# A change to a kernel

A Trainium2 kernel in raw Bass. Each change is traced through the code before it is run; then its result is given, and at the end why.

## The inputs

From the reference program:

~~~python
kernel_name = 'mk_macaron_d1_jaxref_r8_247ae2'
_drawn_inputs = setup_inputs
def setup_inputs(seed: int=0):
    np.random.seed(seed)
    _w = jnp.asarray
    def _L0_attn_setup():
        import jax, jax.numpy as jnp
        import numpy as np
        N_HEAD = 16
        def _phi(x):
            return jax.nn.silu(x) + 1.0
        key = jax.random.key(seed)
        ks = jax.random.split(key, 8)
        B, T, D = (8, 512, 128)
        s = 0.02
        return {'x': jax.random.normal(ks[0], (B, T, D), jnp.float32), 'Wq': jax.random.normal(ks[1], (D, D), jnp.float32) * s, 'bq': jax.random.normal(ks[2], (D,), jnp.float32) * s, 'Wk': jax.random.normal(ks[3], (D, D), jnp.float32) * s, 'Wv': jax.random.normal(ks[4], (D, D), jnp.float32) * s, 'bv': jax.random.normal(ks[5], (D,), jnp.float32) * s, 'Wo': jax.random.normal(ks[6], (D, D), jnp.float32) * s, 'bo': jax.random.normal(ks[7], (D,), jnp.float32) * s}
    _L0_attn_in = _L0_attn_setup()
    def _L0_ffn_setup():
        import jax, jax.numpy as jnp
        import numpy as np
        B, S, H = (2, 256, 128)
        E_ROUTED = 8
        TOP_K = 2
        I = 256
        key = jax.random.key(seed)
        ks = jax.random.split(key, 9)
        s = 0.02
        return {'x': jax.random.normal(ks[0], (B, S, H), dtype=jnp.float32), 'shared_gate': jax.random.normal(ks[1], (I, H), dtype=jnp.float32) * s, 'shared_up': jax.random.normal(ks[2], (I, H), dtype=jnp.float32) * s, 'shared_down': jax.random.normal(ks[3], (H, I), dtype=jnp.float32) * s, 'gate_w': jax.random.normal(ks[4], (E_ROUTED, H, I), dtype=jnp.float32) * s, 'up_w': jax.random.normal(ks[5], (E_ROUTED, H, I), dtype=jnp.float32) * s, 'down_w': jax.random.normal(ks[6], (E_ROUTED, I, H), dtype=jnp.float32) * s, 'router_w': jax.random.normal(ks[7], (E_ROUTED, H), dtype=jnp.float32) * s, 'routing_bias': jnp.zeros((E_ROUTED,), dtype=jnp.float32)}
    _L0_ffn_in = _L0_ffn_setup()
    _d = {'L0_attn_x': _L0_attn_in['x'], 'L0_attn_Wq': _L0_attn_in['Wq'], 'L0_attn_bq': _L0_attn_in['bq'], 'L0_attn_Wk': _L0_attn_in['Wk'], 'L0_attn_Wv': _L0_attn_in['Wv'], 'L0_attn_bv': _L0_attn_in['bv'], 'L0_attn_Wo': _L0_attn_in['Wo'], 'L0_attn_bo': _L0_attn_in['bo'], 'L0_ffn_shared_gate': _L0_ffn_in['shared_gate'], 'L0_ffn_shared_up': _L0_ffn_in['shared_up'], 'L0_ffn_shared_down': _L0_ffn_in['shared_down'], 'L0_ffn_gate_w': _L0_ffn_in['gate_w'], 'L0_ffn_up_w': _L0_ffn_in['up_w'], 'L0_ffn_down_w': _L0_ffn_in['down_w'], 'L0_ffn_router_w': _L0_ffn_in['router_w'], 'L0_ffn_routing_bias': _L0_ffn_in['routing_bias']}
    _x0 = _d['L0_attn_x']
    _d['L0_attn_x'] = jax.random.normal(jax.random.fold_in(jax.random.key(seed), 1), (32, 256, 128), dtype=_x0.dtype)
    del _x0
    return _d
def setup_inputs(seed=0):
    import zlib
    import numpy as np
    out = dict(_drawn_inputs(seed))
    spreads = {'L0_ffn_routing_bias': (0.0, 0.8)}
    factors = {'L0_attn_bq': 22.833,
     'L0_attn_bo': 8.0,
     'L0_ffn_shared_gate': 8.0,
     'L0_ffn_shared_up': 8.0,
     'L0_ffn_shared_down': 8.0,
     'L0_ffn_gate_w': 8.0,
     'L0_ffn_up_w': 8.0,
     'L0_ffn_down_w': 8.0,
     'L0_ffn_router_w': 8.0}
    for name, (base, spread) in spreads.items():
        noise = np.random.default_rng([zlib.crc32(name.encode()), seed]).standard_normal(out[name].shape)
        drawn = base * np.exp(spread * noise) if base else spread * noise
        out[name] = jnp.asarray(drawn.astype(out[name].dtype))
    for name, factor in factors.items():
        out[name] = (out[name] * factor).astype(out[name].dtype)
    return out
~~~

## The kernel

This version passes the check below. Parts that the changes do not touch are left out, as marked.

~~~python
from contextlib import ExitStack
import concourse.bass as bass
from concourse import mybir
F32 = mybir.dt.float32
F32R = mybir.dt.float32r
BF16 = mybir.dt.bfloat16
I32 = mybir.dt.int32
ALU = mybir.AluOpType
ACT = mybir.ActivationFunctionType
AX_X = mybir.AxisListType.X
P = 128
SUB = 4
# ... lines 13 to 18 left out
INNER = 256
HALVES = INNER // P
WIDE = 2 * INNER + HALVES * P
# ... lines 22 to 31 left out
XT_RING = 4
SEND_TO_RING = 4
TILES = 16
BATCHES = (((0,), (1,)) + tuple((t, t + 1) for t in range(2, TILES, 2)),
           tuple((t,) for t in range(TILES)))
MOST = max(len(b) for b in BATCHES[0]) * SUB
BATCH_OF = [[b for b, ts in enumerate(bs) for _ in ts] for bs in BATCHES]
FFN, ATTN = "ffn", "attention"
# ... lines 40 to 43 left out
def norm_calls():
    calls = [[(FFN, 0, t) for t in ts] for ts in ((0,), (1,), (2, 3), (4, 5), (6, 7, 8, 9), (10, 11, 12, 13), (14, 15))]
    calls += [[(ATTN, 1, t) for t in range(t0, t0 + 4)] for t0 in range(0, 12, 4)]
    for t in range(TILES):
        calls.append([(FFN, 1, t)])
# ... lines 49 to 54 left out
TRANSPOSED = [(FFN, 0, t) for t in range(TILES)] + [
    item for i in TURNS for item in ((ATTN, 1, i + 2), (FFN, 1, i - LAG_T)) if 0 <= item[2] < TILES]
TR = {item: m for m, item in enumerate(TRANSPOSED)}
ROUTE_STEPS = 26
LOGITS_READ, MASK_STEP, SAFE_STEP, RECIP_STEP, RANKS_READ = 2, 14, 17, 18, 20
NORM_STEPS, POWER_STEPS = 10, 2
POWER_AFTER = 4
STEPS_OF = [POWER_STEPS if items[0][:2] == (FFN, 1) else NORM_STEPS for items in NORMS]
# ... lines 63 to 69 left out
FIRST_STEPS, TABLE_STEPS = 19, 36
# ... lines 71 to 75 left out
def macaron(nc, x_in, w_experts, router_wT, routing_bias, w_attn, bq, bv, bo, out):
    tokens = x_in.shape[0]
    tiles = TILES
# ... lines 79 to 88 left out
    with ExitStack() as ctx:
# ... lines 90 to 104 left out
        w_dn = sb("w_dn", [P, EXPERTS, HALVES, P])
# ... lines 106 to 124 left out
        before = sb("before", [P, P], BF16)
# ... lines 126 to 146 left out
        xT_hi = ring(XT_RING, "xT_hi", [P, TT], F32R)
        xT_lo = ring(XT_RING, "xT_lo", [P, TT], F32R)
# ... lines 149 to 168 left out
        mask = {n: sb(f"mask{n}", [P, n * SUB + 1, ROUTED], BF16) for n in sorted({len(b) for bs in BATCHES for b in bs})}
# ... lines 170 to 217 left out
        memsets, consts_ready, counted, pad_ready = sem("memsets"), sem("consts_ready"), sem("counted"), sem("pad_ready")
# ... lines 219 to 258 left out
        def xT_of(item):
# ... lines 260 to 262 left out
            return xT_hi[t % XT_RING], xT_lo[t % XT_RING]
# ... lines 264 to 274 left out
        def batch_no(f, b):
            return f * len(BATCHES[0]) + b
# ... lines 277 to 282 left out
        def last_slot(f, t):
            full = PICKS * TT // ROWS
            last_tile = BATCHES[f][BATCH_OF[f][t]][-1]
# ... lines 286 to 300 left out
        def halves(a):
            return a.rearrange("p (c n) -> p c n", c=HALVES)
        block = ctx.enter_context(nc.Block())
        @block.sync
        def _(sp):
# ... lines 306 to 347 left out
            for f in range(2):
# ... lines 349 to 353 left out
                sp.wait_ge(table_step, f * TABLE_STEPS + FIRST_STEPS + 1)
# ... lines 355 to 381 left out
        def _(pool):
# ... lines 383 to 392 left out
            pool.affine_select(out=ident[:], in_=ident[:], compare_op=ALU.not_equal, fill=1.0, base=0,
                               pattern=[[-1, P]], channel_multiplier=1).then_inc(consts_ready, 1)
# ... lines 395 to 400 left out
            pool.affine_select(out=before[:], in_=before[:], compare_op=ALU.is_ge, fill=0.0, base=-1,
                               pattern=[[1, P]], channel_multiplier=-1).then_inc(consts_ready, 1)
# ... lines 403 to 406 left out
            pool.affine_select(out=heads, in_=heads, compare_op=ALU.is_ge, fill=0.0, base=HEAD - 1,
                               pattern=[[HEAD, HEADS], [0, HEAD]], channel_multiplier=-1).then_inc(consts_ready, 1)
            def deviation(t):
                q = NORM_OF[(FFN, 1, t)][0]
                pool.wait_ge(norm_step, STEPS_BEFORE[q] + 1)
                for kind, f, s in NORMS[q - 2]:
                    if kind == FFN:
                        pool.wait_ge(send_xn_done, f * tiles + s + 1)
                pool.tensor_tensor(rstd[q % 2][:, 0:SUB], var[:], neg_half[:], ALU.pow).then_inc(rstd_done, 1)
            def ffn_tile(f, t):
                b = BATCH_OF[f][t]
                i = t - BATCHES[f][b][0]
                pool.wait_ge(route_step, (batch_no(f, b) + 1) * ROUTE_STEPS)
# ... lines 420 to 435 left out
                    pool.indirect_dma_start(
                        y_rows, bass.IndirectOffsetOnAxis(ap=y_to[k][:, j:j + 1], axis=0),
                        y_out[f][k][:, j, :], None).then_inc(y_sent[k], 16)
            for f in range(2):
                if f == 1:
                    for t in range(LAG_G):
                        deviation(t)
                for t in range(tiles):
                    ffn_tile(f, t)
                for s in range(slots):
                    slot_tile(f, s)
        @block.scalar
        def _(act):
            def split_high(e):
                act.wait_ge(w_loaded[e % 2], (e // 2 + 1) * 16)
                act.activation(w_gu[:, e, 0, :], w_raw[e % 2][:], ACT.Copy).then_inc(split_hi, 1)
            def high(item):
                kind, f, t = item
                act.wait_ge(xT_psum, TR[item] + 1)
                if kind == ATTN:
                    wait_count(act, proj_psum, 3 * (t - 1))
                elif f * tiles + t >= XT_RING:
                    act.wait_ge(gu_psum, 2 * (f * tiles + t - XT_RING) + 2)
                act.activation(xT_of(item)[0][:], tr_bank[:], ACT.Copy).then_inc(xT_hi_done, 1)
            def normalise(t):
                item = (ATTN, 1, t)
                act.wait_ge(norm_step, normalised_after(item))
                wait_count(act, xT_psum, TR[(ATTN, 1, t - 2)] + 1 if t > 1 else 0)
                for j in range(SUB):
                    bias, scale = norm_of(item, j)
                    last = act.activation(xn[t % 2][:, j, :], x_sub(t, j), ACT.Identity, bias=bias, scale=scale)
                last.then_inc(xn_done, 1)
            def silu(n, c):
                act.wait_ge(gu_psum, 2 * n + c + 1)
                wait_count(act, h_done, 2 * n + c - 1)
                act.activation(silu_g[c][:], g_bank[c if n < tiles else 0][:], ACT.Silu).then_inc(silu_done, 1)
            def send_normalised(f, t):
                item = (FFN, f, t)
                act.wait_ge(norm_step, normalised_after(item))
                wait_count(act, sent[ring_of(f, t)], sent_count(f, t - SEND_RING))
                for j in range(SUB):
                    bias, scale = norm_of(item, j)
                    last = act.activation(send[ring_of(f, t)][:, 0, j, 0:P], x_sub(t, j), ACT.Identity, bias=bias,
                                          scale=scale)
                last.then_inc(send_xn_done, 1)
            def send_second(f, t):
                k = ring_of(f, t)
                act.wait_ge(send_xn_done, f * tiles + t + 1)
                act.activation(send[k][:, 1, :, 0:P], send[k][:, 0, :, 0:P], ACT.Copy).then_inc(send_copied, 1)
            def route_silu(f, b):
                n = len(BATCHES[f][b]) * SUB
                act.wait_ge(route_step, batch_no(f, b) * ROUTE_STEPS + SAFE_STEP)
                act.activation(score_silu[:, :, 0:n], score_safe[:, :, 0:n], ACT.Silu).then_inc(score_silu_done, 1)
            def normalise_tile(f, t):
                send_normalised(f, t)
                send_second(f, t)
            def dispatch():
                f = 0
                normalise_tile(f, 0)
# ... lines 495 to 514 stand in the diff
                        if t == tiles - 3:
                            act.wait_ge(attn_loaded, 64)
                            act.activation(attn_hi[:], attn_raw[:, 0:3 * P], ACT.Copy).then_inc(split_hi, 1)
# ... lines 518 to 525 stand in the diff
                    act.wait_ge(tables_loaded, tables_count(f, s))
                e = act.value_load(w_table[0:1, s:s + 1], min_val=1, max_val=ROUTED)
                wait_count(act, slot_u_psum, n - 1)
                act.activation(slot_gu[n % 2][:].rearrange("p a n -> p (a n)"),
                               w_gu[:, bass.ds(e, 1)].rearrange("p e a n -> p (e a n)").bitcast(F32),
                               ACT.Copy).then_inc(slot_gu_done, 1)
            def slot_high(f, s):
                n = slot_of(f, s)
                act.wait_ge(slot_xT_psum, n + 1)
                wait_count(act, slot_u_psum, n - 1)
                act.activation(xT_hi[n % 2][:, 0:ROWS], slot_tr[n % 2][:, 0:ROWS], ACT.Copy).then_inc(slot_hi_done, 1)
            def slot_silu(f, s):
                n = slot_of(f, s)
                act.wait_ge(slot_g_psum, n + 1)
                wait_count(act, slot_h_done, n - 1)
                if s == 0:
                    act.wait_ge(h_done, 2 * (f + 1) * tiles)
                act.activation(silu_g[n % 2][:], g_bank[n % 2][:], ACT.Silu).then_inc(slot_silu_done, 1)
            def slot_stage(f):
                act.wait_ge(split_lo, split_expert(ROUTED))
                slot_weights(f, 0)
                slot_high(f, 0)
                for s in range(slots):
                    if s + 1 < slots:
                        slot_high(f, s + 1)
                        slot_weights(f, s + 1)
                    slot_silu(f, s)
            def k_silu(t, h_):
                act.wait_ge(proj_psum, 3 * t + h_ + 1)
                if h_ == 0:
                    wait_count(act, kv_psum, t - 1)
                act.activation(phi_k[t % 2][:, 2 * h_:2 * h_ + 2, :],
                               proj_bank[(3 * t + h_) % 2][:].rearrange("p (j n) -> p j n", j=2)[:, :, 0:P],
                               ACT.Silu, scale=SCALE).then_inc(k_silu_done, 1)
            def k_plus(t):
                act.wait_ge(k_silu_done, 2 * t + 2)
                k_all = phi_k[t % 2].rearrange("p s d -> p (s d)")
                act.activation(k_all, k_all, ACT.Identity, bias=ones[:, 0:1]).then_inc(phi_k_done, 1)
            def q_silu(t):
                act.wait_ge(proj_psum, 3 * t + 3)
                wait_count(act, att_psum, t - 1)
                if t == 0:
                    act.wait_ge(bq_ready, 1)
                act.activation(phi_q[t % 2][:], proj_bank[(3 * t + 2) % 2][:], ACT.Silu, bias=bq_scaled[:, 0:1],
                               scale=SCALE).then_inc(q_silu_done, 1)
            def q_plus(t):
                act.wait_ge(q_silu_done, t + 1)
                act.activation(phi_q[t % 2][:], phi_q[t % 2][:], ACT.Identity, bias=ones[:, 0:1]).then_inc(phi_q_done, 1)
            def kvo_out(t):
                act.wait_ge(kvo_psum, t + 1)
                wait_count(act, att_psum, t)
                act.activation(kvo_sb[:].rearrange("p b d -> p (b d)"), kvo_bank, ACT.Copy).then_inc(kvo_done, 1)
            def middle():
                normalise(0)
                normalise(1)
                for i in TURNS:
                    attn, proj, g, tr = 0 <= i < tiles, 0 <= i + 1 < tiles, 0 <= i - LAG_G < tiles, 0 <= i - LAG_T < tiles
                    if tr:
                        send_normalised(1, i - LAG_T)
                    if i + 2 < tiles:
                        high((ATTN, 1, i + 2))
                    if proj:
                        k_silu(i + 1, 0)
                    if g:
                        route_silu(1, i - LAG_G)
                    if g:
                        silu(tiles + i - LAG_G, 0)
                    if attn:
                        kvo_out(i)
                    if tr:
                        high((FFN, 1, i - LAG_T))
# ... lines 597 to 601 left out
                    if g:
                        silu(tiles + i - LAG_G, 1)
# ... lines 604 to 614 left out
        def _(pe):
# ... lines 616 to 619 left out
            def transpose_x(item):
                kind, f, t = item
                if kind == ATTN:
                    pe.wait_ge(xn_done, t + 1)
                    rows_ = xn[t % 2]
                else:
                    pe.wait_ge(send_xn_done, f * tiles + t + 1)
                    rows_ = send[ring_of(f, t)][:, 0, :, 0:P]
                wait_count(pe, xT_lo_done, TR[item])
                for j in range(SUB):
                    last = pe.transpose(tr_bank[:, j * P:(j + 1) * P], rows_[:, j, :], ident[:])
                last.then_inc(xT_psum, 1)
            def router(f, t):
                b = BATCH_OF[f][t]
                i = (t - BATCHES[f][b][0]) * SUB
                pe.wait_ge(xT_lo_done, TR[(FFN, f, t)] + 1)
                if i == 0 and batch_no(f, b) > 0:
                    pe.wait_ge(route_step, (batch_no(f, b) - 1) * ROUTE_STEPS + (RANKS_READ if f else LOGITS_READ))
                for j in range(SUB):
                    s = slice(j * P, (j + 1) * P)
                    logits = route_bank[:, 2 * (i + j) * ROUTED:2 * (i + j + 1) * ROUTED]
                    pe.matmul(logits, xT_hi[t % XT_RING][:, s], router_parts[:], start=True, stop=False)
                    last = pe.matmul(logits, xT_lo[t % XT_RING][:, s], router_parts[:], start=False, stop=True)
                if t == BATCHES[f][b][-1]:
                    last.then_inc(logits_psum, 1)
            def ranks(f, b):
                n = len(BATCHES[f][b]) * SUB
                mask_ = mask[len(BATCHES[f][b])]
                pe.wait_ge(route_step, batch_no(f, b) * ROUTE_STEPS + MASK_STEP)
                out_ap = ranks_at[f][:, 0:(n + 1) * ROUTED]
                pe.matmul(out_ap, before[:], mask_[:].rearrange("p s e -> p (s e)"), start=True, stop=False)
                for j in range(n):
                    last = pe.matmul(out_ap[:, (j + 1) * ROUTED:].rearrange("p (s e) -> p s e", e=ROUTED), all_ones[:],
                                     mask_[:, j, :].unsqueeze(1).to_broadcast([P, n - j, ROUTED]),
                                     start=False, stop=(j == n - 1))
                last.then_inc(ranks_psum, 1)
            def gate_up(n, c, par):
                k = c if n < tiles else 0
                wait_count(pe, h_done, 2 * n + c - (1 if n < tiles else 0))
                w = w_gu[:, 0]
                xs = (xT_hi[par][:], xT_lo[par][:])
                g, u = slice(c * P, (c + 1) * P), slice(INNER + c * P, INNER + (c + 1) * P)
                three(g_bank[k][:], (w[:, 0, g], w[:, 1, g]), xs)
                three(u_bank[k][:], (w[:, 0, u], w[:, 1, u]), xs).then_inc(gu_psum, 1)
            def down_shared(f, t):
                n = f * tiles + t
                if n == 0:
                    pe.wait_ge(down_loaded, 16)
                pe.wait_ge(h_done, 2 * n + 2)
                wait_count(pe, shared_added, n)
                if f == 1:
                    pe.wait_ge(x_attended, min(t + LAG_G + 2, tiles))
                for j in range(SUB):
                    s = slice(j * P, (j + 1) * P)
                    for c in range(HALVES):
                        last = pe.matmul(shared_bank[:, s], h[t % 2][c][:, s], w_dn[:, 0, c, :], start=(c == 0),
                                         stop=(c == HALVES - 1))
                last.then_inc(shared_psum, 1)
            def gate_up_tile(f, t):
                for c in range(HALVES):
                    gate_up(f * tiles + t, c, t % XT_RING)
            def dispatch():
                f = 0
# ... lines 683 to 709 stand in the diff
            def slot_transpose(f, s):
                n = slot_of(f, s)
                pe.wait_ge(rows_loaded[n % ROW_RING], rows_count(n))
                wait_count(pe, slot_lo_done, n - 1)
                for j in range(JS):
                    last = pe.transpose(slot_tr[n % 2][:, j * P:(j + 1) * P], rows[f][n % ROW_RING][:, j, 0:P], ident[:])
                last.then_inc(slot_xT_psum, 1)
            def slot_gate_up(f, s):
                n = slot_of(f, s)
                par = n % 2
                pe.wait_ge(slot_lo_done, n + 1)
                pe.wait_ge(slot_gu_done, n + 1)
                wait_count(pe, slot_h_done, n - 1)
                w = slot_gu[par]
                xs = (xT_hi[par][:, 0:ROWS], xT_lo[par][:, 0:ROWS])
                for bank_, base, signal in ((g_bank[par], 0, slot_g_psum), (u_bank[par], INNER, slot_u_psum)):
                    for c in range(HALVES):
                        i = slice(base + c * P, base + (c + 1) * P)
                        last = three(bank_[:, c * ROWS:(c + 1) * ROWS], (w[:, 0, i], w[:, 1, i]), xs)
                    last.then_inc(signal, 1)
            def slot_down(f, s):
                n = slot_of(f, s)
                par = n % 2
                e = pe.value_load(w_table[0:1, s:s + 1], min_val=1, max_val=ROUTED)
                pe.wait_ge(slot_h_done, n + 1)
                wait_count(pe, y_out_done, n - 1)
                if s == 0:
                    pe.wait_ge(shared_added, (f + 1) * tiles)
                for j in range(JS):
                    for c in range(HALVES):
                        last = pe.matmul(y_bank[par][:, j * P:(j + 1) * P],
                                         h[par][0][:, c * ROWS + j * P:c * ROWS + (j + 1) * P],
                                         w_dn[:, bass.ds(e, 1), c, :].rearrange("p e n -> p (e n)"),
                                         start=(c == 0), stop=(c == HALVES - 1))
                last.then_inc(slot_y_psum, 1)
            def slot_stage(f):
                pe.wait_ge(route_step, batch_no(f + 1, 0) * ROUTE_STEPS)
                slot_transpose(f, 0)
                down_shared(f, tiles - 1)
                for s in range(slots):
                    if s + 1 < slots:
                        slot_transpose(f, s + 1)
                    slot_gate_up(f, s)
                    if s > 0:
                        slot_down(f, s - 1)
                slot_down(f, slots - 1)
            def project(t, h_):
                hi, lo = xT_of((ATTN, 1, t))
                if h_ == 0:
                    pe.wait_ge(xT_lo_done, TR[(ATTN, 1, t)] + 1)
                    wait_count(pe, v_done, 2 * t)
                else:
                    wait_count(pe, q_silu_done, t)
                for j in range(2):
                    s = slice((2 * h_ + j) * P, (2 * h_ + j + 1) * P)
                    last = three(proj_bank[(3 * t + h_) % 2][:, j * 2 * P:(j + 1) * 2 * P], (hi[:, s], lo[:, s]),
                                 (attn_hi[:, P:3 * P], attn_lo[:, P:3 * P]))
                last.then_inc(proj_psum, 1)
            def query(t):
# ... lines 769 to 798 left out
            def middle():
                for i in TURNS:
# ... lines 801 to 809 left out
                    if g:
                        ranks(1, i - LAG_G)
                    if g:
                        gate_up(tiles + i - LAG_G, 0, (i - LAG_G) % XT_RING)
                    if attn:
                        times_wo(i)
                    if tr:
                        transpose_x((FFN, 1, i - LAG_T))
# ... lines 818 to 821 left out
                    if tr:
                        router(1, i - LAG_T)
                    if proj:
                        query(i + 1)
                    if g:
                        gate_up(tiles + i - LAG_G, 1, (i - LAG_G) % XT_RING)
                    if 0 <= i - LAG_G - 1 < tiles - 1:
                        down_shared(1, i - LAG_G - 1)
            pe.wait_ge(consts_ready, 1)
# ... lines 831 to 836 left out
        def _(dve):
            stats_made = [0]
            stats_at = {}
            def norm_stats(item):
                kind, f, t = item
                q, i = NORM_OF[item]
                if kind == FFN and f == 0 and t in x_waits:
                    dve.wait_ge(*x_waits[t])
                if kind == FFN and f == 1:
# ... lines 846 to 856 left out
            def normaliser(q, first, last):
# ... lines 858 to 864 left out
                for step in range(first, last):
# ... lines 866 to 882 left out
                    if step == 8:
                        for kind, f, t in NORMS[q - 2] if q > 1 else ():
                            if kind == FFN:
# ... lines 886 to 891 left out
            def variance(t):
                q = NORM_OF[(FFN, 1, t)][0]
                dve.wait_ge(stats_done, stats_at[(FFN, 1, t)])
                wait_count(dve, rstd_done, t)
                dve.tensor_scalar(var[:], stats[q % 2][:, 0:SUB, 2], 1.0 / P, EPS, ALU.mult, ALU.add).then_inc(norm_step, 1)
            def shift_rows(t):
                q = NORM_OF[(FFN, 1, t)][0]
                dve.wait_ge(rstd_done, t + 1)
                for kind, f, s in NORMS[q - 2]:
                    if kind == FFN:
# ... lines 902 to 908 left out
            def low(item):
                hi, lo = xT_of(item)
                dve.wait_ge(xT_hi_done, TR[item] + 1)
                dve.tensor_tensor(lo[:], tr_bank[:], hi[:].bitcast(F32), ALU.subtract).then_inc(xT_lo_done, 1)
            def multiply(n, c):
                dve.wait_ge(silu_done, 2 * n + c + 1)
                wait_count(dve, shared_psum, n - 1)
                dve.tensor_tensor(h[n % 2][c][:], silu_g[c][:], u_bank[c if n < tiles else 0][:],
                                  ALU.mult).then_inc(h_done, 1)
            def add_shared(f, t):
                dve.wait_ge(shared_psum, f * tiles + t + 1)
                dve.scalar_tensor_tensor(out=x_tile(t), in0=shared_bank[:], scalar=0.5, in1=x_tile(t), op0=ALU.mult,
                                         op1=ALU.add).then_inc(shared_added, 1)
# ... lines 922 to 925 left out
            def route(f, b, first, last):
                ts = BATCHES[f][b]
                n = len(ts) * SUB
                base = batch_no(f, b) * ROUTE_STEPS
# ... lines 930 to 943 left out
                for step in range(first, last):
# ... lines 945 to 967 left out
                    if step == 13:
                        op = dve.tensor_tensor(mask[len(ts)][:, 0:n, :], pick[:, 0, 0:n], pick[:, 1, 0:n], ALU.add)
# ... lines 970 to 988 left out
                    if step == 21:
                        for t in BATCHES[f][b - SEND_TO_RING] if b >= SEND_TO_RING else ():
# ... lines 991 to 999 left out
                    if step == 25:
                        op = dve.scalar_tensor_tensor(
                            out=number_weight[:, :, ts[0] * SUB:ts[0] * SUB + n, 1], in0=picks(prob), scalar=0.5,
                            in1=inv_total[:, 0:n].unsqueeze(1).to_broadcast([P, PICKS, n]), op0=ALU.mult, op1=ALU.mult)
                    op.then_inc(route_step, 1)
            def row_tails(f, b):
                dve.wait_ge(route_step, (batch_no(f, b) + 1) * ROUTE_STEPS)
                for t in BATCHES[f][b]:
                    wait_count(dve, sent[ring_of(f, t)], sent_count(f, t - SEND_RING))
                    dve.tensor_copy(send[ring_of(f, t)][:, :, :, NUMBER:NUMBER + 2], number_weight[:, :, t * SUB:(t + 1) * SUB, :]
                                    ).then_inc(row_tail_done, 1)
            def slot_table(f, first, last):
                early = BATCH_OF[f][COUNTED - 1] + 1
                for n in range(first, last):
                    whole = n >= FIRST_STEPS
                    k = n - FIRST_STEPS if whole else n
                    nb = len(BATCHES[f]) if whole else early
# ... lines 1017 to 1022 left out
                    if n == 0:
                        dve.wait_ge(route_step, batch_no(f, early) * ROUTE_STEPS)
                    elif n == FIRST_STEPS:
                        dve.wait_ge(route_step, batch_no(f + 1, 0) * ROUTE_STEPS)
# ... lines 1027 to 1044 left out
                        op = dve.tensor_tensor(grid(blocks[:, 0:width]), grid(blocks[:, 0:width]),
                                               limit.unsqueeze(1).to_broadcast([P, nb + 1, ROUTED]), ALU.max if whole else ALU.min)
                    if k == 5:
                        op = dve.tensor_tensor(opened[:, 1:width], blocks[:, 1:width], blocks[:, 0:width - 1], ALU.add)
                    if k == 6:
                        op = dve.tensor_tensor(partly[:, 3:width], opened[:, 3:width], opened[:, 1:width - 2], ALU.add)
                    if k == 7:
                        op = dve.tensor_tensor(opened[:, 7:width], partly[:, 7:width], partly[:, 3:width - 4], ALU.add)
                    if k == 8:
                        if n == 8 and f == 0:
                            dve.wait_ge(cells_ready, 2)
                        op = dve.tensor_scalar(passed[:, 1:n_cells + 1], opened[:, ROUTED:width], slot_number, None, ALU.is_le)
                    if k == 9:
                        op = dve.tensor_tensor(in_cell[:, 0:n_cells + 1], passed[:, 0:n_cells + 1], passed[:, 1:n_cells + 2],
                                               ALU.subtract)
                    if k == 10:
                        op = dve.tensor_tensor(partly[:, ROUTED:width], blocks[:, ROUTED:width], opened[:, ROUTED:width],
                                               ALU.subtract)
                    if k == 11:
                        op = dve.scalar_tensor_tensor(out=grid(cell_value[:, 0, 0:n_cells]), in0=grid(partly[:, ROUTED:width]),
                                                      scalar=float(ROWS), in1=region_start.unsqueeze(1).to_broadcast(cells_of),
                                                      op0=ALU.mult, op1=ALU.add)
                    if whole and k == 12:
                        op = dve.tensor_scalar(cell_value[:, 0, n_cells:n_cells + 1], opened[:, width - 1:width], -float(ROWS),
                                               float(ROUTED * region), ALU.mult, ALU.add)
                    if k == (13 if whole else 12):
                        op = dve.tensor_tensor(slot_value[:, :, 0:n_cells + 1], cell_value[:, :, 0:n_cells + 1],
                                               in_cell[:, 0:n_cells + 1].unsqueeze(1).to_broadcast([P, 2, n_cells + 1]), ALU.mult)
                    if k == (14 if whole else 13):
                        op = dve.tensor_reduce(slot_sum[:], slot_value[:, :, 0:n_cells + 1], AX_X, ALU.add)
                    if k == (15 if whole else 14):
                        op = dve.scalar_tensor_tensor(out=slot_sum[:, 0:1], in0=slot_number, scalar=float(ROWS),
                                                      in1=slot_sum[:, 0:1], op0=ALU.mult, op1=ALU.add)
                    if k == (16 if whole else 15):
                        wait_count(dve, tables_loaded, tables_count(f, 0) - (0 if whole else 32))
                        op = dve.tensor_copy(slot_int[:], slot_sum[:])
                    if n == 16:
                        op = dve.tensor_scalar(partly[:, ROUTED - 1:width], opened[:, ROUTED - 1:width], float(FIRST_SLOTS), None,
                                               ALU.min)
                    if n == 17:
                        op = dve.tensor_tensor(in_cell[:, 0:n_cells], partly[:, ROUTED:width], partly[:, ROUTED - 1:width - 1],
                                               ALU.subtract)
                    if n == 18:
                        op = dve.tensor_reduce(taken[:], in_cell[:, 0:n_cells].rearrange("p (b e) -> p e b", e=ROUTED), AX_X, ALU.add)
                    op.then_inc(table_step, 1)
            def add_pick(f, t, w):
                n = f * tiles + t
                if w == 0:
                    dve.wait_ge(y_loaded[t % Y_RING], (n // Y_RING + 1) * 16)
                else:
                    dve.wait_ge(first_added, n + 1)
                dve.tensor_tensor(x_tile(t), y_in[t % Y_RING][:, w, :], x_tile(t), ALU.add).then_inc((first_added, both_added)[w], 1)
            def multiply_tile(f, t):
                for c in range(HALVES):
                    multiply(f * tiles + t, c)
            def dispatch():
                f = 0
                constants()
                norm(1)
                low((FFN, f, 0))
# ... lines 1105 to 1128 stand in the diff
                    if ts[0] == COUNTED:
                        paddings()
                    if ts[0] == COUNTED + 2:
                        slot_table(f, 0, FIRST_STEPS)
                    for t in ts:
                        if 1 <= t < EXPERTS:
                            split_low(t)
                        if t == tiles - 3:
                            dve.wait_ge(split_hi, SPLIT_ATTN)
                            dve.tensor_tensor(attn_lo[:], attn_raw[:, 0:3 * P], attn_hi[:].bitcast(F32),
                                              ALU.subtract).then_inc(split_lo, 1)
                            dve.wait_ge(bo_ready, 2)
                            dve.tensor_tensor(bo_lo[:], bo_rows[:], bo_hi[:].bitcast(F32), ALU.subtract).then_inc(bo_ready, 1)
                            dve.wait_ge(consts_ready, 1)
                            dve.tensor_scalar(bo_first[:], bo_hi[:].bitcast(F32), ident[0:2, 0:1], None, ALU.mult).then_inc(bo_ready, 1)
                            dve.wait_ge(bo_ready, 4)
                            dve.scalar_tensor_tensor(out=bo_parts[:], in0=bo_lo[:], scalar=ident[0:2, 1:2], in1=bo_first[:],
                                                     op0=ALU.mult, op1=ALU.add).then_inc(bo_ready, 1)
                            dve.tensor_scalar(bq_scaled[:], bq_col[:], SCALE, None, ALU.mult).then_inc(bq_ready, 1)
            def slot_low(f, s):
                n = slot_of(f, s)
                dve.wait_ge(slot_hi_done, n + 1)
                dve.tensor_tensor(xT_lo[n % 2][:, 0:ROWS], slot_tr[n % 2][:, 0:ROWS],
                                  xT_hi[n % 2][:, 0:ROWS].bitcast(F32), ALU.subtract).then_inc(slot_lo_done, 1)
            def slot_multiply(f, s):
                n = slot_of(f, s)
                par = n % 2
                dve.wait_ge(slot_silu_done, n + 1)
                dve.wait_ge(slot_u_psum, n + 1)
                wait_count(dve, slot_y_psum, n - 1)
                dve.tensor_tensor(h[par][0][:], silu_g[par][:], u_bank[par][:], ALU.mult).then_inc(slot_h_done, 1)
            def slot_results(f, s):
                n = slot_of(f, s)
                k, row = n % OUT_RING, rows[f][n % ROW_RING]
                dve.wait_ge(rows_loaded[n % ROW_RING], rows_count(n))
                wait_count(dve, y_sent[k], y_sent_count(n - OUT_RING))
                if s == 0:
                    dve.wait_ge(sent[ring_of(f, RESULTS_TILE)], sent_count(f, RESULTS_TILE))
                dve.tensor_copy(y_to[k][:], row[:, :, NUMBER]).then_inc(y_to_done, 1)
                dve.wait_ge(slot_y_psum, n + 1)
                dve.tensor_tensor(y_out[f][k][:], y_bank[n % 2][:, 0:ROWS].rearrange("p (j d) -> p j d", j=JS),
                                  row[:, :, WEIGHT:WEIGHT + 1].to_broadcast([P, JS, P]), ALU.mult).then_inc(y_out_done, 1)
            def slot_stage(f):
                slot_low(f, 0)
                add_shared(f, tiles - 1)
                for s in range(slots):
                    if s > 1:
                        slot_results(f, s - 2)
                    if s + 1 < slots:
                        slot_low(f, s + 1)
                    slot_multiply(f, s)
                    if s == 0:
                        slot_table(f, FIRST_STEPS + 1, TABLE_STEPS)
                    for t in range(LATE if f == 0 else tiles):
                        if first_add(f, t) == s:
                            add_pick(f, t, 0)
                        if first_add(f, t) + 1 == s:
                            add_pick(f, t, 1)
                            if f == 0:
                                norm_stats((ATTN, 1, t))
# ... lines 1189 to 1239 left out
            def middle():
                for i in TURNS:
# ... lines 1242 to 1245 left out
                    if i + 2 < tiles:
                        low((ATTN, 1, i + 2))
# ... lines 1248 to 1251 left out
                    if g:
                        route(1, i - LAG_G, RECIP_STEP, ROUTE_STEPS)
                        row_tails(1, i - LAG_G)
                        if i - LAG_G == tiles - 1:
                            slot_table(1, FIRST_STEPS, FIRST_STEPS + 1)
                        multiply(tiles + i - LAG_G, 0)
                    if tr:
                        low((FFN, 1, i - LAG_T))
# ... lines 1260 to 1265 left out
                    if 0 <= step < FIRST_STEPS:
                        slot_table(1, step, min(step + 2, FIRST_STEPS))
                    if attn:
                        add_attention(i)
                        norm_stats((FFN, 1, i))
                        variance(i)
                    if tr:
                        route(1, i - LAG_T, 0, MASK_STEP)
# ... lines 1274 to 1277 left out
                    if g:
                        multiply(tiles + i - LAG_G, 1)
                    if tr:
                        route(1, i - LAG_T, MASK_STEP, RECIP_STEP)
                    if 0 <= i - LAG_G - 1 < tiles - 1:
                        add_shared(1, i - LAG_G - 1)
            dispatch()
            slot_stage(0)
            dve.wait_ge(consts_ready, 3)
# ... lines 1287 to 1318 left out
~~~

## The check

Each version is built for the chip and then run in the instruction-level simulator with its race detector on. The run must end, and the outputs must be finite and agree with the reference within bounds. A version can fail by a data race, a semaphore race, a deadlock, NaN or inf, wrong values, a read of memory that it has not written, or a refusal by the build. The simulator fills memory that was never written with NaN and refuses most reads of bytes that still belong to an earlier tile.

## Change 1, to the kernel above

~~~diff
--- before.py
+++ after.py
@@ -495,20 +495,21 @@
                 high((FFN, f, 0))
                 split_high(0)
                 normalise_tile(f, 1)
+                route_silu(f, 0)
                 for b, ts in enumerate(BATCHES[f]):
                     ahead = BATCHES[f][b + 1] if b + 1 < len(BATCHES[f]) else ()
+                    for t in ahead:
+                        high((FFN, f, t))
+                    for c in range(HALVES):
+                        silu(f * tiles + ts[0], c)
                     if ahead:
-                        high((FFN, f, ahead[0]))
-                    for t in ahead[1:]:
-                        normalise_tile(f, t)
-                    silu(f * tiles + ts[0], 0)
-                    route_silu(f, b)
-                    for t in ahead[1:]:
-                        high((FFN, f, t))
-                    silu(f * tiles + ts[0], 1)
+                        route_silu(f, b + 1)
                     for t in ts[1:]:
                         for c in range(HALVES):
                             silu(f * tiles + t, c)
+                    if b + 2 < len(BATCHES[f]):
+                        for t in BATCHES[f][b + 2]:
+                            normalise_tile(f, t)
                     for t in ts:
                         if 1 <= t < EXPERTS:
                             split_high(t)
@@ -518,8 +519,6 @@
                             act.activation(bo_hi[:], bo_rows[:], ACT.Copy).then_inc(bo_ready, 1)
                             act.wait_ge(ones_ready, 1)
                             act.activation(ones_rows[:], ones[0:2, :], ACT.Copy).then_inc(bo_ready, 1)
-                    if b + 2 < len(BATCHES[f]):
-                        normalise_tile(f, BATCHES[f][b + 2][0])
             def slot_weights(f, s):
                 n = slot_of(f, s)
                 if s in (0, FIRST_SLOTS):
@@ -683,27 +682,27 @@
                 transpose_x((FFN, f, 0))
                 pe.wait_ge(split_lo, SPLIT_ROUTER)
                 router(f, 0)
+                transpose_x((FFN, f, 1))
+                pe.wait_ge(consts_ready, 2)
+                ranks(f, 0)
+                router(f, 1)
                 pe.wait_ge(split_lo, split_expert(0))
-                pe.wait_ge(consts_ready, 2)
                 for b, ts in enumerate(BATCHES[f]):
                     ahead = BATCHES[f][b + 1] if b + 1 < len(BATCHES[f]) else ()
                     n = f * tiles + ts[0]
-                    if ahead:
+                    if b > 0 and ahead:
                         transpose_x((FFN, f, ahead[0]))
-                    if b == 0:
-                        gate_up(n, 0, ts[0] % XT_RING)
-                    ranks(f, b)
-                    if b > 0:
-                        gate_up(n, 0, ts[0] % XT_RING)
-                    if ahead:
-                        router(f, ahead[0])
-                    for t in ahead[1:]:
-                        transpose_x((FFN, f, t))
-                    gate_up(n, 1, ts[0] % XT_RING)
-                    for t in ahead[1:]:
-                        router(f, t)
                     if b > 0:
                         down_shared(f, ts[0] - 1)
+                    if b > 0 and ahead:
+                        router(f, ahead[0])
+                        transpose_x((FFN, f, ahead[1]))
+                    gate_up(n, 0, ts[0] % XT_RING)
+                    if b > 0 and ahead:
+                        router(f, ahead[1])
+                    gate_up(n, 1, ts[0] % XT_RING)
+                    if ahead:
+                        ranks(f, b + 1)
                     for t in ts[1:]:
                         gate_up_tile(f, t)
                         down_shared(f, t - 1)
@@ -1105,24 +1104,34 @@
                 split_low(0)
                 norm_stats((FFN, f, 2))
                 norm_stats((FFN, f, 3))
+                route(f, 0, 0, MASK_STEP)
+                low((FFN, f, 1))
+                route(f, 0, MASK_STEP, ROUTE_STEPS)
+                row_tails(f, 0)
                 for b, ts in enumerate(BATCHES[f]):
                     ahead = BATCHES[f][b + 1] if b + 1 < len(BATCHES[f]) else ()
-                    route(f, b, 0, MASK_STEP)
+                    n = f * tiles + ts[0]
+                    if b > 0 and ahead:
+                        low((FFN, f, ahead[0]))
+                    if b > 0:
+                        add_shared(f, ts[0] - 1)
+                    if b > 0 and ahead:
+                        low((FFN, f, ahead[1]))
+                        multiply(n, 0)
                     if ahead:
-                        low((FFN, f, ahead[0]))
-                    route(f, b, MASK_STEP, ROUTE_STEPS)
-                    row_tails(f, b)
-                    if not ahead:
-                        slot_table(f, FIRST_STEPS, FIRST_STEPS + 1)
+                        route(f, b + 1, 0, MASK_STEP)
                     if b == 0:
                         normaliser(NORM_OF[(FFN, f, 2)][0], 0, NORM_STEPS)
-                    for t in ahead[1:]:
-                        low((FFN, f, t))
+                    if b == 0 or not ahead:
+                        multiply(n, 0)
+                    multiply(n, 1)
+                    if ahead:
+                        route(f, b + 1, MASK_STEP, ROUTE_STEPS)
+                        row_tails(f, b + 1)
+                        if b + 2 == len(BATCHES[f]):
+                            slot_table(f, FIRST_STEPS, FIRST_STEPS + 1)
                     if 0 < b < len(BATCHES[f]) - 2 and NORM_OF[(FFN, f, BATCHES[f][b + 2][0])][1] == 0:
                         norm(NORM_OF[(FFN, f, BATCHES[f][b + 2][0])][0])
-                    multiply_tile(f, ts[0])
-                    if b > 0:
-                        add_shared(f, ts[0] - 1)
                     for t in ts[1:]:
                         multiply_tile(f, t)
                         add_shared(f, t - 1)
~~~

### Trace

1. Hunks in order.
 - Scalar `dispatch`, first hunk: `route_silu(f, 0)` moves ahead of the batch loop. Inside the loop the order becomes all of `high` for `ahead`, both `silu` calls, `route_silu(f, b + 1)`, the remaining silus, then `normalise_tile` for batch b + 2. Touches `xT_hi`, `tr_bank`, `score_silu`, `silu_g`, `send`; semaphores `xT_hi_done`, `route_step`, `gu_psum`, `send_xn_done`.
 - Scalar `dispatch`, second hunk: the trailing `normalise_tile(f, BATCHES[f][b + 2][0])` is removed, since the loop above now covers it.
 - Tensor `dispatch`: `transpose_x` of tile 1, `consts_ready`, `ranks(f, 0)` and `router(f, 1)` come before the loop. The loop then runs transpose, `down_shared`, router, transpose, `gate_up`, router, `gate_up`, `ranks(f, b + 1)`. Touches `tr_bank`, `route_bank`, `ranks_at`, `g_bank`, `u_bank`, `shared_bank`.
 - Vector `dispatch`: the route of batch 0 is placed before the loop, split at `MASK_STEP` around `low((FFN, f, 1))`. In the loop, routes run one batch ahead, with `low`, `add_shared` and `multiply` reordered. Touches `xT_lo`, `h`, `mask`, `send` tails, `route_step`, `xT_lo_done`, `h_done`.

2. Numbers. `BATCHES[0]` is (0,), (1,), (2,3), ..., (14,15): 9 batches, b = 0 to 8. `TRANSPOSED` starts with the FFN f = 0 tiles in order, so `TR[(FFN, 0, t)]` is t. `batch_no(0, b)` is b. `ROUTE_STEPS` is 26, `MASK_STEP` 14, `SAFE_STEP` 17. The step loop ends with `op.then_inc(route_step, 1)`, one per step, so `route(f, 0, 0, 14)` leaves `route_step` at 14.

3. Scalar queue at the start, expanded: `normalise_tile(0)`, `high(0)`, `split_high(0)`, `normalise_tile(1)`, `route_silu(0, 0)`, then for b = 0 with `ahead = (1,)`: `high(1)`, `silu(0, 0)`, `silu(0, 1)`, `route_silu(0, 1)`, `normalise_tile(2)`, `normalise_tile(3)`.
 `high(0)` waits `xT_psum` 1, from `transpose_x` of tile 0, which waits `send_xn_done` 1. That is met. `xT_hi_done` becomes 1.

4. Tensor queue at the start: transpose 0, `split_lo` wait, `router(0)` waiting `xT_lo_done` 1, then transpose 1, `consts_ready` 2, `ranks(0)`, `router(1)`.
 Transpose 1 waits `send_xn_done` 2 (scalar `normalise_tile(1)`, ahead of `route_silu`) and `xT_lo_done` 1 (`low(0)`). Both are met, so `xT_psum` reaches 2. `ranks(0)` waits `route_step` 14, which step 13 of the route supplies. `router(1)` then waits `xT_lo_done` 2, which is `low(1)`.

5. Vector queue at the start: `low(0)`, some left-out or unchanged lines up to `norm_stats` of tiles 2 and 3, then `route(f, 0, 0, 14)`, `low(1)`, `route(f, 0, 14, 26)`, `row_tails(f, 0)`.
 Question: can `low(1)` run? Its line is `dve.wait_ge(xT_hi_done, TR[item] + 1)`, so it needs `xT_hi_done` >= 2. The second increment comes only from `high((FFN, 0, 1))`: `high` carries the one printed `then_inc(xT_hi_done, 1)`, and the scalar calls run in order.

6. Question: can the scalar engine reach `high(1)`? In front of it stands `route_silu(f, 0)`, with `act.wait_ge(route_step, batch_no(f, b) * ROUTE_STEPS + SAFE_STEP)`, that is `route_step` >= 17. Only 14 increments come before `low(1)`. Steps 14, 15 and 16 belong to `route(f, 0, MASK_STEP, ROUTE_STEPS)`, which stands behind `low(1)` on the vector queue.
 So vector at `low(1)` waits for scalar `high(1)`, and scalar at `route_silu(0)` waits for vector step 16. The Trainium skill's PSUM page calls the ScalarE and VectorE queues strict FIFO, so neither can pass its blocked wait.

7. Could another supplier break the cycle? `route_step` is incremented in the printed code only inside the vector `route`; the pool and the tensor engine only wait on it. Left-out lines cannot put a further tile-1 `high` on the scalar queue before this point, because lines from `f = 0` and `normalise_tile(f, 0)` into the hunk are contiguous.
 The old order had `high((FFN, f, ahead[0]))` at the head of the b = 0 trip, before `route_silu(f, b)`, so the wait for 17 came after the increment to 2. The change removed exactly that precedence. The cycle stands.

8. Does the pattern recur later? At b = 0 in the loop, `route(f, 1, 0, 14)` needs `router(1)`, then `multiply(0, 0)` and `multiply(0, 1)` need `silu(0, c)`; scalar runs those silus before `route_silu(f, 1)`. That order is consistent.
 At b = 1, scalar `high(2)` and `high(3)` come first, before `silu(1, c)`. Vector runs `low(2)`, `add_shared(0)`, `low(3)`, `multiply(1, 0)`, then the route of batch 2. No new cycle in the scalar-vector pair; only the prologue inverts the order.

9. Ring reuse on later trips: `high(4)` at b = 2 waits `gu_psum` 2, from tile 0, issued at b = 0 on the tensor queue. `high(5)` waits 4, from tile 1 at b = 1. Both precede transposes 4 and 5, so `xT_hi` slots are free.
 At b = 8 `ahead` is empty: tensor runs `down_shared(13)`, `gate_up` for 14 and 15 and `down_shared(14)`; vector multiplies 14 in the `not ahead` branch. Counts agree: `h_done` increments twice per tile throughout.

10. `tr_bank` sharing: transpose 3 at b = 1 waits `xT_lo_done` 3, from `low(2)`, which vector runs before `add_shared(0)`; `down_shared(0)` precedes transpose 3 on the tensor queue and needs `h_done` 2 from b = 0. This closes.

11. Weighing. The prologue cycle is independent of timing: vector holds `route_step` at 14 in front of `low(1)`, scalar demands 17 before `high(1)`. Tensor stops too, at `router(1)`. It is met within the first tiles, before any suspect memory access, and no race or value fault can precede it from the changed lines. The forecast is a run that cannot end.

Verdict before the run: it deadlocks (chance of passing: 2 in 100).

### Result

The version deadlocked.

~~~text
DeadlockException: Deadlock detected!
simulate(): machine quiescent with 22 timeline(s) still parked — deadlock:
  core 0 I-17843: parked on SemWait { wait: SyncWait { sync_type: semaphore, id: 125, ant_name: Some("xT_hi_done"), wait_mode: sem_ge_imm, wait_value: Some(2), wait_reg: None }, receive_overhead_ns: 7 }
  core 0 I-2747: parked on SemWait { wait: SyncWait { sync_type: semaphore, id: 128, ant_name: Some("route_step"), wait_mode: sem_ge_imm, wait_value: Some(26), wait_reg: None }, receive_overhead_ns: 8 }
  core 0 I-4813: parked on SemWait { wait: SyncWait { sync_type: semaphore, id: 128, ant_name: Some("route_step"), wait_mode: sem_ge_imm, wait_value: Some(17), wait_reg: None }, receive_overhead_ns: 8 }
[cut]
~~~

## Trying a fix

Step 6 found it: vector's `low(1)` is parked on `xT_hi_done` 2 and scalar's `route_silu(f, 0)` on `route_step` 17; the 26 is pool's `ffn_tile`. The message is cut. A repair must put `high` of tile 1 ahead of `route_silu(f, 0)`.

~~~diff
--- before.py
+++ after.py
@@ -496,9 +496,10 @@
                 split_high(0)
                 normalise_tile(f, 1)
-                route_silu(f, 0)
                 for b, ts in enumerate(BATCHES[f]):
                     ahead = BATCHES[f][b + 1] if b + 1 < len(BATCHES[f]) else ()
                     for t in ahead:
                         high((FFN, f, t))
+                    if b == 0:
+                        route_silu(f, 0)
                     for c in range(HALVES):
                         silu(f * tiles + ts[0], c)
~~~

`high` of tile 1 now needs only transpose 1, so `low(1)` runs, `ranks(0)` precedes `router(1)`, and `route_step` reaches 17 before any silu is needed. All batches still get one `route_silu`. Later trips close on the printed waits. The remaining risk is left-out code: the value of `COUNTED` decides whether the early `slot_table` still precedes the moved `FIRST_STEPS` call, and the bank of `ranks_at[0]` is not printed. A pass is more likely than not. Chance of passing: 76 in 100.

The patched version passed the check.

The run confirms that the wait cycle is gone; the patched version was not run on a chip. The patch cures it without extra order, giving up only the place of `route_silu(f, 0)` ahead of tile 1's `high`. "A repair must put" is too strong: moving `low((FFN, f, 1))` behind the second half of the route would also supply step 16. "the 26 is pool's `ffn_tile`" is only likely, since other waits are left out.

## Why change 1 failed

The deciding rule is that a queue cannot pass its own blocked wait. The Trainium skill's page on debugging hangs names unsatisfiable semaphore waits as a cause of hangs. Before the change, tile 1's `high` stood ahead of `route_silu` on the scalar queue, and that order let the vector queue go past `low`. A chip would hang too; not run.

The trace in hindsight. The forecast was right. Step 6 decided it, and step 5 supplied the need for the second increment. Step 7's claim that left-out lines bring no other supplier rests partly on lines not printed; the message, with the waits for `xT_hi_done` 2 and `route_step` 17 still parked, bears the conclusion out. The later trips that steps 8 to 10 closed are borne out in the simulator: the patched version passed with the order of their calls unchanged.

To carry over. When calls are hoisted out of a pipelined loop on several queues, expand each queue's prologue and check that the increments each wait needs stand, on the supplier's queue, ahead of any wait that itself needs the waiting queue to go further. Here a hoisted `route_silu` needed step 16 of a route that was split around a `low` needing a later `high` on the same scalar queue.
